# A change to a kernel

A Trainium2 kernel in raw Bass. Each change is traced through the code before it is run; then its result is given, and at the end why.

## The inputs

The reference program's inputs, by name, type and shape:

~~~text
x: float32 [2, 128, 256]
ctx_2048: float32 [2, 2048, 256]
mask_BxS2_bk0: bool [2, 2048]
L0_attn_in_proj_w: float32 [256, 1024]
L0_attn_conv_w: float32 [512, 1, 4]
L0_attn_conv_b: float32 [512]
L0_attn_x_proj_w: float32 [512, 160]
L0_attn_dt_proj_w: float32 [128, 512]
L0_attn_dt_proj_b: float32 [512]
L0_attn_out_proj_w: float32 [512, 256]
L0_attn_A_log: float32 [512, 16]
L0_attn_D_param: float32 [512]
L0_ffn_gate_w: float32 [16, 256]
L0_ffn_w13: float32 [16, 352, 256]
L0_ffn_w2: float32 [16, 256, 176]
L0_ffn_sw13: float32 [704, 256]
L0_ffn_sw2: float32 [256, 352]
~~~

## The kernel

This version passes the check below. Parts that the changes do not touch are left out, as marked.

~~~python
from contextlib import ExitStack
import concourse.bass as bass
from concourse import mybir
F32 = mybir.dt.float32
BF16 = mybir.dt.bfloat16
U8 = mybir.dt.uint8
ALU = mybir.AluOpType
ACT = mybir.ActivationFunctionType
AX = mybir.AxisListType
def build(nc, x, ctx_t, ctx_n, mask, in_w, chan, x_w, dt_w, out_w, gate_w, w13, w2, out):
    P = 128
    B, T, D = x.shape
    KEYS = ctx_n.shape[1]
    KD = D // P
    KB = KEYS // 512
    C = out_w.shape[0]
    CT = C // P
    R = dt_w.shape[0]
    N = (x_w.shape[1] - R) // 2
    TAPS = 4
    E = gate_w.shape[1]
    PAIRS = w13.shape[0]
    I = w13.shape[3] // 2
    TOPK = 6
    HC = [(0, P), (P, P), (2 * P, 2 * I - 2 * P)]
    SCALE = float(D) ** -0.5
    LN_EPS, RMS_EPS = 1e-5, 1e-6
    MASKED = -1e30
    NBC = 2 * N * T // 512
    with ExitStack() as ctx:
        def sb(name, shape, dt=F32):
            return ctx.enter_context(nc.sbuf_tensor(name, shape, dt))
        def psum(name, shape, dt=F32):
            return ctx.enter_context(nc.psum_tensor(name, shape, dt))
        def sem(name):
            return ctx.enter_context(nc.semaphore(name))
        work = psum("work", [P, 4, 512])
# ... lines 38 to 55 left out
        def ctxT_sb(b):
            return big[:, 2 * b * ctx_len:(2 * b + 1) * ctx_len].rearrange("p (c k) -> p c k", c=KD)
        def ctxN_sb(b):
            return big[:, (2 * b + 1) * ctx_len:(2 * b + 2) * ctx_len].rearrange("p (c d) -> p c d", d=D)
# ... lines 60 to 62 left out
        def w2_off(p):
            return w13_len + (PAIRS - 1 - p) * 3 * D
# ... lines 65 to 71 left out
        NCH = TAPS + 3 + N
        chan_sb = sb("chan_sb", [P, CT, NCH])
        half_sb = sb("half_sb", [P, CT, TAPS + 1])
        negA_sb = sb("negA_sb", [P, CT, N])
        ones_bf = sb("ones_bf", [1, P], BF16)
        ident = sb("ident", [P, P])
# ... lines 78 to 95 left out
        bc_sb = [bc0[:, :], probs[:, :, :].rearrange("p a k -> p (a k)")]
# ... lines 97 to 111 left out
        dt_sb = sb("dt_sb", [P, B, CT, T])
        dtu_sb = sb("dtu_sb", [P, B, CT, T])
        ss = sb("ss", [P, B, 3])
        sse = sb("sse", [P, B, 3])
        rr = sb("rr", [P, B, 3])
        dtn = sb("dtn", [P, R])
        dtT = sb("dtT", [P, T])
        bcn = sb("bcn", [P, 2, N])
        bcr = sb("bcr", [P, 2, N])
        parts = sb("parts", [P, 3, 2, N], BF16)
        partsT = sb("partsT", [3 * 2 * N, T], BF16)
        dA = sb("dA", [P, 2, N, T])
        st = sb("st", [P, 2, N, T])
        mask_u8 = st[0:1, 0].rearrange("p n t -> p (n t)")[:, 0:B * KEYS // 4].bitcast(U8)
        y_sb = sb("y_sb", [P, T])
        y2_sb = sb("y2_sb", [P, T])
        ffn_buf = sb("ffn_buf", [P, 8 * I + 6 * P])
        tg = ffn_buf[:, 0:4 * I].rearrange("p (k i) -> p k i", k=4)
        h_sb = ffn_buf[:, 4 * I:8 * I].rearrange("p (k i) -> p k i", k=2)
        hT = ffn_buf[:, 8 * I:8 * I + 6 * P].rearrange("p (k c) -> p k c", k=2)
        mask_sb = ffn_buf[0:1, 0:B * KEYS // 2].bitcast(BF16)
        nlg = sb("nlg", [P, B])
        ex = sb("ex", [P, E])
# ... lines 135 to 149 left out
        stored = sem("stored")
        s = {}
        for name in """zeroed ident_ready ident_bf_ready pick_half pick_ready mask_ready ones_ready consts_ready
                half_ready A_exp A_ready pads_ready dA0_ready
                scores_ready max4_done max_done nm_ready valid_ready probs_ready pT_psum pT_act pT_dve
                readout_ready sum_done rinv_done rvalid_ready x1_ready
                h_ready gate_ready hpad_ready tap0_done tap_done tanh_h u_ready tanh_g sg_ready
                xp_ready ss_ready sse_ready rr_ready dtn_ready bcn_ready part0 rest1 part1 part2
                dtT_psum dtT_ready partsT_psum partsT_ready z_psum z_ready abs_ready e_ready w_ready nc_ready
                ln_ready q_ready dt_ready dtu_ready bc_psum bc_even bc_odd y_psum
                dA_ready dBu_ready scan_done mulC_done y_ready y2_ready yg_ready
                op_ready x2_ready
                lg_ready nlg_ready ex_ready exr_ready sc_ready v8_ready v8s_ready tks_ready rep_ready chosen_ready
                tke_ready tkr_ready cw_ready cw_const sentinel
                gu_ready tg_ready t1_ready hf_ready tr_ready hT_ready w2_done fin_ready""".split():
            s[name] = sem(name)
        bn_done = [sem(f"bn_done{l}") for l in range(3)]
        var_ready = [sem(f"var_ready{l}") for l in range(3)]
        ve_ready = [sem(f"ve_ready{l}") for l in range(3)]
        rstd_ready = [sem(f"rstd_ready{l}") for l in range(3)]
        xn_ready = [sem(f"xn_ready{l}") for l in range(3)]
        xT_psum = [sem(f"xT_psum{l}") for l in range(3)]
        xT_ready = [sem(f"xT_ready{l}") for l in range(3)]
        on_pe = [True] * CT + [False] * CT
        def state_used(eng, k):
            if on_pe[k]:
                eng.wait_ge(s["y_psum"], sum(on_pe[:k + 1]))
            else:
                eng.wait_ge(s["y_ready"], k + 1 - sum(on_pe[:k + 1]))
        def bc_copied(eng, b, n):
            eng.wait_ge(s["bc_even"], NBC // 2 * b + (n + 1) // 2)
            if n > 1:
                eng.wait_ge(s["bc_odd"], NBC // 2 * b + n // 2)
        block = ctx.enter_context(nc.Block())
        @block.sync
        def _(sp):
            def load_ctx(b):
                src = ctx_t[b].rearrange("(c p) k -> p c k", p=P)
# ... lines 188 to 192 left out
                for j in range(2):
                    sp.dma_start(ctxN_sb(b)[:, j * half:(j + 1) * half, :],
                                 nat[:, j * half:(j + 1) * half, :]).then_inc(ld_ctxN[b][j], 16)
            sp.dma_start(x_sb[:, :, :], x.rearrange("b t d -> t b d")).then_inc(ld_x, 16)
            sp.dma_start(mask_u8[:, :], mask).then_inc(ld_mask, 16)
            load_ctx(0)
            sp.dma_start(inw_sb[:, :, :], in_w.rearrange("(c p) n -> p c n", p=P)).then_inc(ld_inw, 16)
# ... lines 200 to 231 left out
        def _(pool):
            g = nc.gpsimd
            g.memset(ident[:, :], 0.0).then_inc(s["zeroed"], 1)
            pool.wait_ge(s["zeroed"], 1)
            g.affine_select(out=ident[:, :], in_=ident[:, :], compare_op=ALU.not_equal, fill=1.0, base=0,
                            pattern=[[-1, P]], channel_multiplier=1).then_inc(s["ident_ready"], 1)
            g.memset(neghalf[:, :], -0.5).then_inc(s["consts_ready"], 1)
            pool.wait_ge(s["consts_ready"], 1)
            def rsqrt_var(l, b):
                pool.wait_ge(var_ready[l], b + 1)
                g.tensor_scalar(ve[:, b, l:l + 1], mv[:, b, l, 1:2], LN_EPS, None, ALU.add).then_inc(ve_ready[l], 1)
                pool.wait_ge(ve_ready[l], b + 1)
                g.tensor_tensor(rstd[:, b, l:l + 1], ve[:, b, l:l + 1], neghalf[:, 0:1],
                                ALU.pow).then_inc(rstd_ready[l], 1)
            def rsqrt_rms(b):
                pool.wait_ge(s["ss_ready"], 3 * (b + 1))
                g.tensor_scalar(sse[:, b, :], ss[:, b, :], RMS_EPS, None, ALU.add).then_inc(s["sse_ready"], 1)
                pool.wait_ge(s["sse_ready"], b + 1)
                g.tensor_tensor(rr[:, b, :], sse[:, b, :], neghalf[:, :], ALU.pow).then_inc(s["rr_ready"], 1)
            def inputs(b, i):
                if i == 0:
                    pool.wait_ge(s["dtu_ready"], b + 1)
                    bc_copied(pool, b, NBC // 2)
                k = CT * b + i
                if k >= 2:
                    state_used(pool, k - 2)
                bm = bc_sb[b][:, 0:N * T].rearrange("p (n t) -> p n t", n=N)
                g.tensor_tensor(st[:, k % 2], bm, dtu_sb[:, b, i:i + 1, :].to_broadcast([P, N, T]),
                                ALU.mult).then_inc(s["dBu_ready"], 1)
            rsqrt_var(0, 0)
            rsqrt_var(0, 1)
            rsqrt_var(1, 0)
            rsqrt_rms(0)
            rsqrt_var(1, 1)
            inputs(0, 0)
            inputs(0, 1)
            rsqrt_rms(1)
            inputs(0, 2)
            inputs(0, 3)
            inputs(1, 0)
            inputs(1, 1)
            rsqrt_var(2, 0)
            inputs(1, 2)
            inputs(1, 3)
            rsqrt_var(2, 1)
        @block.scalar
        def _(act):
            a = nc.scalar
            def xT_copy(l, b):
                act.wait_ge(xT_psum[l], b + 1)
                a.copy(xT_sb[:, b].rearrange("p c t -> p (c t)"), xt_ps[:, 0:D]).then_inc(xT_ready[l], 1)
            def softmax_exp(b):
                act.wait_ge(s["nm_ready"], b + 1)
                for j in range(KB):
                    a.activation(p_sb[:, j * 512:(j + 1) * 512], work[:, j, :], ACT.Exp, bias=nm[:, b:b + 1],
                                 scale=SCALE, accum_out=sum4[:, b, j:j + 1]).then_inc(s["probs_ready"], 1)
            def pT_copy(b, j):
                act.wait_ge(s["pT_psum"], KB * b + j + 1)
                a.copy(probs[:, 1, j * 512:(j + 1) * 512], work[:, j, :]).then_inc(s["pT_act"], 1)
            def gate_tanh(b):
                if b:
                    act.wait_ge(s["dt_ready"], b)
                act.wait_ge(s["gate_ready"], b + 1)
                a.activation(thg[:, :, :].rearrange("p c t -> p (c t)"), gate_ps[:, :], ACT.Tanh,
                             scale=0.5).then_inc(s["tanh_g"], 1)
            def conv_tanh(b):
                act.wait_ge(s["tap_done"], (TAPS - 1) * CT * (b + 1))
                a.activation(th[:, :, :], cg[:, :, :], ACT.Tanh).then_inc(s["tanh_h"], 1)
            def squares(b):
                act.wait_ge(s["xp_ready"], b + 1)
                for k, (lo, n) in enumerate([(0, R), (R, N), (R + N, N)]):
                    a.activation(z_sb[:, k, 0:n], xp_ps[:, lo:lo + n], ACT.Square, scale=float(n) ** -0.5,
                                 accum_out=ss[:, b, k:k + 1]).then_inc(s["ss_ready"], 1)
            def dt_side(b):
                act.wait_ge(s["dtT_psum"], b + 1)
                a.copy(dtT[:, :], dtT_ps).then_inc(s["dtT_ready"], 1)
            def softplus_exp(b):
                act.wait_ge(s["z_ready"], b + 1)
                a.activation(th[:, :, :], z_sb[:, :, :], ACT.Abs).then_inc(s["abs_ready"], 1)
                act.wait_ge(s["abs_ready"], b + 1)
                a.activation(thg[:, :, :], th[:, :, :], ACT.Exp, scale=-1.0).then_inc(s["e_ready"], 1)
            def softplus_ln(b):
                act.wait_ge(s["w_ready"], b + 1)
                a.activation(th[:, :, :], cg[:, :, :], ACT.Ln).then_inc(s["ln_ready"], 1)
            def bc_copy(b, j):
                act.wait_ge(s["bc_psum"], NBC * b + j + 1)
                a.copy(bc_sb[b][:, j * 512:(j + 1) * 512], bc_ps[j % 2][:, :])\
                    .then_inc(s["bc_odd" if j % 2 else "bc_even"], 1)
            def decays(b, i):
                k = CT * b + i
                if i == 0:
                    act.wait_ge(s["dt_ready"], b + 1)
                if k >= 2:
                    act.wait_ge(s["scan_done"], k - 1)
                for n in range(N):
                    last = a.activation(dA[:, k % 2, n, 1:T], dt_sb[:, b, i, 1:T], ACT.Exp,
                                        scale=negA_sb[:, i, n:n + 1])
                last.then_inc(s["dA_ready"], 1)
            def gate_exp(b):
                act.wait_ge(s["nlg_ready"], b + 1)
                a.activation(ex[:, :], lg_ps, ACT.Exp, bias=nlg[:, b:b + 1],
                             accum_out=exs[:, :]).then_inc(s["ex_ready"], 1)
            def ffn_tanh(b, p):
                for e in range(2):
                    k = 2 * (PAIRS * b + p) + e
                    act.wait_ge(s["gu_ready"], k + 1)
                    if k >= 4:
                        act.wait_ge(s["hf_ready"], k - 3)
                    a.activation(tg[:, k % 4, :], work[:, k % 4, 0:I], ACT.Tanh, scale=0.5).then_inc(s["tg_ready"], 1)
            def hT_copy(b, p):
                k = PAIRS * b + p
                act.wait_ge(s["tr_ready"], k + 1)
                if k >= 2:
                    act.wait_ge(s["w2_done"], k - 1)
                a.copy(hT[:, k % 2, 0:2 * P], tr_ps[:, 0:2 * P]).then_inc(s["hT_ready"], 1)
                m = HC[2][1]
                a.copy(hT[0:m, k % 2, 2 * P:3 * P], tr_ps[0:m, 2 * P:3 * P]).then_inc(s["hT_ready"], 1)
            xT_copy(0, 0)
            xT_copy(0, 1)
            softmax_exp(0)
            pT_copy(0, 0)
            pT_copy(0, 2)
            act.wait_ge(ld_chan, 16)
            a.activation(negA_sb[:, :, :], chan_sb[:, :, TAPS + 3:NCH], ACT.Exp).then_inc(s["A_exp"], 1)
            xT_copy(1, 0)
            gate_tanh(0)
            conv_tanh(0)
            softmax_exp(1)
            squares(0)
            dt_side(0)
            softplus_exp(0)
            pT_copy(1, 0)
            pT_copy(1, 2)
            softplus_ln(0)
            for j in (1, 3, 5):
                bc_copy(0, j)
            bc_copy(0, 7)
            act.wait_ge(s["A_ready"], 1)
            act.wait_ge(s["dA0_ready"], 2)
            decays(0, 0)
            xT_copy(1, 1)
            gate_tanh(1)
            decays(0, 1)
            conv_tanh(1)
            squares(1)
            dt_side(1)
            decays(0, 2)
            softplus_exp(1)
            softplus_ln(1)
            for j in range(NBC):
                bc_copy(1, j)
            decays(0, 3)
            decays(1, 0)
            xT_copy(2, 0)
            gate_exp(0)
            decays(1, 1)
            ffn_tanh(0, 0)
            for p in range(1, PAIRS):
                ffn_tanh(0, p)
                hT_copy(0, p - 1)
                if p in (2, 5):
                    decays(1, 2 + p // 5)
            hT_copy(0, PAIRS - 1)
            xT_copy(2, 1)
            gate_exp(1)
            ffn_tanh(1, 0)
            for p in range(1, PAIRS):
                ffn_tanh(1, p)
                hT_copy(1, p - 1)
            hT_copy(1, PAIRS - 1)
        @block.vector
        def _(dve):
# ... lines 404 to 408 left out
            def ln_apply(l, b, src):
# ... lines 410 to 412 left out
                v.tensor_scalar(xn_sb[:, b, :], src, mv[:, b, l, 0:1], rstd[:, b, l:l + 1],
                                ALU.subtract, ALU.mult).then_inc(xn_ready[l], 1)
            def bank_max(b, j):
                dve.wait_ge(s["scores_ready"], KB * b + j + 1)
                v.reduce_max(mx4[:, b, j:j + 1], work[:, j, :], AX.X).then_inc(s["max4_done"], 1)
            def row_max(b):
                dve.wait_ge(s["max4_done"], KB * (b + 1))
                v.reduce_max(mx[:, b:b + 1], mx4[:, b, :], AX.X).then_inc(s["max_done"], 1)
                dve.wait_ge(s["max_done"], b + 1)
                v.tensor_scalar(nm[:, b:b + 1], mx[:, b:b + 1], -SCALE, None, ALU.mult).then_inc(s["nm_ready"], 1)
                v.tensor_scalar(valid[:, b:b + 1], mx[:, b:b + 1], 0.1 * MASKED, None,
                                ALU.is_gt).then_inc(s["valid_ready"], 1)
            def pT_copy(b, j):
                dve.wait_ge(s["pT_psum"], KB * b + j + 1)
                v.tensor_copy(probs[:, 1, j * 512:(j + 1) * 512], work[:, j, :]).then_inc(s["pT_dve"], 1)
            def attn_sums(b):
                dve.wait_ge(s["probs_ready"], KB * (b + 1))
                v.reduce_sum(rsum[:, b:b + 1], sum4[:, b, :], AX.X).then_inc(s["sum_done"], 1)
                dve.wait_ge(s["sum_done"], b + 1)
                v.reciprocal(rinv[:, b:b + 1], rsum[:, b:b + 1]).then_inc(s["rinv_done"], 1)
                dve.wait_ge(s["rinv_done"], b + 1)
                dve.wait_ge(s["valid_ready"], b + 1)
                v.tensor_tensor(rvalid[:, b:b + 1], rinv[:, b:b + 1], valid[:, b:b + 1],
                                ALU.mult).then_inc(s["rvalid_ready"], 1)
            def residual1(b):
                dve.wait_ge(s["readout_ready"], b + 1)
                dve.wait_ge(s["rvalid_ready"], b + 1)
                v.scalar_tensor_tensor(out=x1_sb[:, b, :], in0=ro_ps, scalar=rvalid[:, b:b + 1],
                                       in1=x_sb[:, b, :], op0=ALU.mult, op1=ALU.add).then_inc(s["x1_ready"], 1)
                dve.wait_ge(s["x1_ready"], b + 1)
                ln_stats(1, b, x1_sb[:, b, :])
                ln_apply(1, b, x1_sb[:, b, :])
# ... lines 445 to 468 left out
            def normed(b):
                dve.wait_ge(s["rr_ready"], b + 1)
                v.tensor_scalar(dtn[:, :], xp_ps[:, 0:R], rr[:, b, 0:1], None, ALU.mult)\
                    .then_inc(s["dtn_ready"], 1)
                v.tensor_tensor(bcn[:, :, :], xp_ps[:, R:R + 2 * N].rearrange("p (a n) -> p a n", a=2),
                                rr[:, b, 1:3].unsqueeze(2).to_broadcast([P, 2, N]),
                                ALU.mult).then_inc(s["bcn_ready"], 1)
                dve.wait_ge(s["bcn_ready"], b + 1)
                v.tensor_copy(parts[:, 0], bcn[:, :, :]).then_inc(s["part0"], 1)
                dve.wait_ge(s["part0"], b + 1)
                v.tensor_tensor(bcr[:, :, :], bcn[:, :, :], parts[:, 0], ALU.subtract).then_inc(s["rest1"], 1)
                dve.wait_ge(s["rest1"], b + 1)
                v.tensor_copy(parts[:, 1], bcr[:, :, :]).then_inc(s["part1"], 1)
                dve.wait_ge(s["part1"], b + 1)
                v.tensor_tensor(parts[:, 2], bcr[:, :, :], parts[:, 1], ALU.subtract).then_inc(s["part2"], 1)
            def partsT_copy(b):
                dve.wait_ge(s["partsT_psum"], b + 1)
                v.tensor_copy(partsT[:, :], partsT_ps).then_inc(s["partsT_ready"], 1)
            def dt_bias(b):
                dve.wait_ge(s["z_psum"], b + 1)
                v.tensor_tensor(z_sb[:, :, :], z_ps[:, :].rearrange("p (c t) -> p c t", c=CT),
                                chan_sb[:, :, TAPS + 1:TAPS + 2].to_broadcast([P, CT, T]),
                                ALU.add).then_inc(s["z_ready"], 1)
            def bc_copy(b, j):
                dve.wait_ge(s["bc_psum"], NBC * b + j + 1)
                v.tensor_copy(bc_sb[b][:, j * 512:(j + 1) * 512], bc_ps[j % 2][:, :])\
                    .then_inc(s["bc_odd" if j % 2 else "bc_even"], 1)
            def softplus_w(b):
                dve.wait_ge(s["e_ready"], b + 1)
                v.tensor_scalar(cg[:, :, :], thg[:, :, :], 1.0, None, ALU.add).then_inc(s["w_ready"], 1)
                dve.wait_ge(s["w_ready"], b + 1)
                v.scalar_tensor_tensor(out=thg[:, :, :], in0=cg[:, :, :], scalar=-1.0, in1=thg[:, :, :],
                                       op0=ALU.add, op1=ALU.subtract).then_inc(s["nc_ready"], 1)
            def softplus_sum(b):
                dve.wait_ge(s["nc_ready"], b + 1)
                v.scalar_tensor_tensor(out=z_sb[:, :, :], in0=z_sb[:, :, :], scalar=0.0, in1=thg[:, :, :],
                                       op0=ALU.max, op1=ALU.subtract).then_inc(s["q_ready"], 1)
                dve.wait_ge(s["q_ready"], b + 1)
                dve.wait_ge(s["ln_ready"], b + 1)
                v.tensor_tensor(dt_sb[:, b], z_sb[:, :, :], th[:, :, :], ALU.add).then_inc(s["dt_ready"], 1)
                dve.wait_ge(s["dt_ready"], b + 1)
                v.tensor_tensor(dtu_sb[:, b], dt_sb[:, b], u_sb[:, b], ALU.mult).then_inc(s["dtu_ready"], 1)
            def scan(b, i):
                k = CT * b + i
                cm = bc_sb[b][:, N * T:2 * N * T]
                flat = st[:, k % 2].rearrange("p n t -> p (n t)")
                dve.wait_ge(s["dA_ready"], k + 1)
                dve.wait_ge(s["dBu_ready"], k + 1)
                v.tensor_tensor_scan(flat, dA[:, k % 2].rearrange("p n t -> p (n t)"), flat, 0.0,
                                     ALU.mult, ALU.add).then_inc(s["scan_done"], 1)
                dve.wait_ge(s["scan_done"], k + 1)
                if i == 0:
                    bc_copied(dve, b, NBC)
                v.tensor_tensor(flat, flat, cm, ALU.mult).then_inc(s["mulC_done"], 1)
                if not on_pe[k]:
                    dve.wait_ge(s["mulC_done"], k + 1)
                    dve.wait_ge(s["y2_ready"], k)
                    v.reduce_sum(y_sb[:, :], st[:, k % 2].rearrange("p n t -> p t n"), AX.X)\
                        .then_inc(s["y_ready"], 1)
            def gated(b, i):
                k = CT * b + i
                state_used(dve, k)
                if k:
                    dve.wait_ge(s["yg_ready"], k)
                v.scalar_tensor_tensor(out=y2_sb[:, :], in0=u_sb[:, b, i], scalar=chan_sb[:, i, TAPS + 2:TAPS + 3],
                                       in1=work[:, i, 0:T] if on_pe[k] else y_sb[:, :],
                                       op0=ALU.mult, op1=ALU.add).then_inc(s["y2_ready"], 1)
                dve.wait_ge(s["y2_ready"], k + 1)
                v.scalar_tensor_tensor(out=sg_sb[:, b, i], in0=y2_sb[:, :], scalar=0.5, in1=sg_sb[:, b, i],
                                       op0=ALU.mult, op1=ALU.mult).then_inc(s["yg_ready"], 1)
            def residual2(b):
                dve.wait_ge(s["op_ready"], b + 1)
                v.tensor_tensor(x2_sb[:, b, :], op_ps, x1_sb[:, b, :], ALU.add).then_inc(s["x2_ready"], 1)
                dve.wait_ge(s["x2_ready"], b + 1)
                ln_stats(2, b, x2_sb[:, b, :])
                ln_apply(2, b, x2_sb[:, b, :])
            def route(b):
                dve.wait_ge(s["lg_ready"], b + 1)
                v.tensor_reduce(nlg[:, b:b + 1], lg_ps, AX.X, ALU.max, negate=True).then_inc(s["nlg_ready"], 1)
                dve.wait_ge(s["ex_ready"], b + 1)
                v.reciprocal(exr[:, :], exs[:, :]).then_inc(s["exr_ready"], 1)
                dve.wait_ge(s["exr_ready"], b + 1)
                v.tensor_scalar(sc[:, 0:E], ex[:, :], exr[:, 0:1], None, ALU.mult).then_inc(s["sc_ready"], 1)
                dve.wait_ge(s["sc_ready"], b + 1)
                v.max(v8[:, :], sc[:, :]).then_inc(s["v8_ready"], 1)
                dve.wait_ge(s["v8_ready"], b + 1)
                v.reduce_sum(tks[:, :], v8[:, 0:TOPK], AX.X).then_inc(s["tks_ready"], 1)
                v.tensor_copy(v8[:, TOPK:8], sc[:, E:E + 2]).then_inc(s["v8s_ready"], 1)
                dve.wait_ge(s["v8s_ready"], b + 1)
                v.match_replace(out=rep[:, :], in_to_replace=v8[:, :], in_values=sc[:, :],
                                imm_value=0.0).then_inc(s["rep_ready"], 1)
                dve.wait_ge(s["tks_ready"], b + 1)
                v.tensor_scalar(tke[:, :], tks[:, :], 1e-20, None, ALU.add).then_inc(s["tke_ready"], 1)
                dve.wait_ge(s["tke_ready"], b + 1)
                v.reciprocal(tkr[:, :], tke[:, :]).then_inc(s["tkr_ready"], 1)
                dve.wait_ge(s["rep_ready"], b + 1)
                v.tensor_tensor(chosen[:, :], sc[:, 0:E], rep[:, 0:E], ALU.subtract).then_inc(s["chosen_ready"], 1)
                dve.wait_ge(s["chosen_ready"], b + 1)
                dve.wait_ge(s["tkr_ready"], b + 1)
                v.tensor_scalar(cw[:, b, 0:E], chosen[:, :], tkr[:, 0:1], 0.5, ALU.mult, ALU.mult)\
                    .then_inc(s["cw_ready"], 1)
            def ffn_h(b, p):
                if p == 0:
                    dve.wait_ge(s["cw_ready"], b + 1)
                k0 = 2 * (PAIRS * b + p)
                for k in (k0, k0 + 1):
                    dve.wait_ge(s["tg_ready"], k + 1)
                    v.scalar_tensor_tensor(out=tg[:, k % 4, :], in0=tg[:, k % 4, :], scalar=1.0,
                                           in1=work[:, k % 4, 0:I], op0=ALU.add, op1=ALU.mult)\
                        .then_inc(s["t1_ready"], 1)
                if k0 >= 4:
                    dve.wait_ge(s["tr_ready"], k0 // 2 - 1)
                for k in (k0, k0 + 1):
                    e = k - k0
                    dve.wait_ge(s["t1_ready"], k + 1)
                    v.scalar_tensor_tensor(out=h_sb[:, (k0 // 2) % 2, e * I:(e + 1) * I], in0=tg[:, k % 4, :],
                                           scalar=cw[:, b, 2 * p + e:2 * p + e + 1],
                                           in1=work[:, k % 4, I:2 * I], op0=ALU.mult, op1=ALU.mult)\
                        .then_inc(s["hf_ready"], 1)
            def finish(b):
                dve.wait_ge(s["w2_done"], PAIRS * (b + 1))
                v.tensor_tensor(fin_sb[:, b, :], acc_ps[:, b * D:(b + 1) * D], x2_sb[:, b, :],
                                ALU.add).then_inc(s["fin_ready"], 1)
            v.memset(ones_bf[:, :], 1.0).then_inc(s["ones_ready"], 1)
            v.memset(hpad[:, :, 0:TAPS - 1], 0.0).then_inc(s["pads_ready"], 1)
            for k in range(2):
                v.memset(dA[:, k, :, 0:1], 0.0).then_inc(s["dA0_ready"], 1)
            v.memset(cw[:, :, E:E + 2], 0.5).then_inc(s["cw_const"], 1)
            v.memset(sc[:, E:E + 1], -1.0).then_inc(s["sentinel"], 1)
            v.memset(sc[:, E + 1:E + 2], -2.0).then_inc(s["sentinel"], 1)
            dve.wait_ge(ld_x, 16)
            ln_stats(0, 0, x_sb[:, 0, :])
            ln_stats(0, 1, x_sb[:, 1, :])
            ln_apply(0, 0, x_sb[:, 0, :])
            ln_apply(0, 1, x_sb[:, 1, :])
            dve.wait_ge(ld_mask, 16)
            for b in range(B):
                v.tensor_scalar(mask_sb[:, b * KEYS:(b + 1) * KEYS], mask_u8[:, b * KEYS:(b + 1) * KEYS],
                                1.0, -MASKED, ALU.subtract, ALU.mult).then_inc(s["mask_ready"], 1)
            dve.wait_ge(s["ident_ready"], 1)
            v.tensor_copy(ident_bf[:, :], ident[:, :]).then_inc(s["ident_bf_ready"], 1)
            Q = 2 * N
            v.tensor_tensor(tmp_pick[:, :], ident[0:3 * Q, 0:Q], ident[0:3 * Q, Q:2 * Q],
                            ALU.add).then_inc(s["pick_half"], 1)
            dve.wait_ge(s["pick_half"], 1)
            v.tensor_tensor(pick[:, :], tmp_pick[:, :], ident[0:3 * Q, 2 * Q:3 * Q],
                            ALU.add).then_inc(s["pick_ready"], 1)
            for j in range(KB):
                bank_max(0, j)
# ... lines 618 to 624 left out
            dve.wait_ge(s["A_exp"], 1)
            v.tensor_scalar(negA_sb[:, :, :], negA_sb[:, :, :], -1.0, None, ALU.mult).then_inc(s["A_ready"], 1)
            residual1(0)
            bank_max(1, 0)
            bank_max(1, 1)
            dve.wait_ge(s["half_ready"], 1)
            dve.wait_ge(s["pads_ready"], 1)
            conv(0)
            bank_max(1, 2)
            bank_max(1, 3)
            row_max(1)
            normed(0)
            partsT_copy(0)
            dt_bias(0)
            pT_copy(1, 1)
            bc_copy(0, 0)
            softplus_w(0)
            bc_copy(0, 2)
            softplus_sum(0)
            bc_copy(0, 4)
            bc_copy(0, 6)
            pT_copy(1, 3)
            attn_sums(1)
            residual1(1)
            scan(0, 0)
            conv(1)
            gated(0, 0)
            normed(1)
            partsT_copy(1)
            scan(0, 1)
            dt_bias(1)
            softplus_w(1)
            softplus_sum(1)
            gated(0, 1)
            scan(0, 2)
            gated(0, 2)
            scan(0, 3)
            gated(0, 3)
            residual2(0)
            dve.wait_ge(s["sentinel"], 2)
            dve.wait_ge(s["cw_const"], 1)
            route(0)
            for i in range(CT):
                ffn_h(0, 2 * i)
                scan(1, i)
                gated(1, i)
                ffn_h(0, 2 * i + 1)
            for p in range(2 * CT, PAIRS):
                ffn_h(0, p)
            residual2(1)
            finish(0)
            route(1)
            for p in range(PAIRS):
                ffn_h(1, p)
            finish(1)
        @block.tensor
        def _(pe):
            t_ = nc.tensor
            def xT(l, b):
# ... lines 684 to 686 left out
                for c in range(KD):
                    last = t_.transpose(xt_ps[:, c * P:(c + 1) * P], xn_sb[:, b, c * P:(c + 1) * P], ident[:, :])
                last.then_inc(xT_psum[l], 1)
            def scores(b, j):
                if j == 0:
                    pe.wait_ge(xT_ready[0], b + 1)
                if b:
                    pe.wait_ge(s["pT_dve" if j % 2 else "pT_act"], KB // 2 * (b - 1) + j // 2 + 1)
                pe.wait_ge(ld_ctxT[b][j], 16)
                for c in range(KD):
                    t_.matmul(work[:, j, :], xT_sb[:, b, c, :], ctxT_sb(b)[:, c, j * 512:(j + 1) * 512],
                              start=(c == 0), stop=False)
                if j == 0:
                    pe.wait_ge(s["mask_ready"], b + 1)
                    pe.wait_ge(s["ones_ready"], 1)
                lo = b * KEYS + j * 512
                t_.matmul(work[:, j, :], ones_bf[:, :], mask_sb[:, lo:lo + 512],
                          start=False, stop=True).then_inc(s["scores_ready"], 1)
            def transposes(b, j):
                pe.wait_ge(s["probs_ready"], KB * b + j + 1)
                for c in range(4):
                    lo = j * 512 + c * P
                    last = t_.transpose(work[:, j, c * P:(c + 1) * P], p_sb[:, lo:lo + P], ident[:, :])
                last.then_inc(s["pT_psum"], 1)
            def readout(b, c0, n):
                if c0 == 0 and b:
                    pe.wait_ge(s["x1_ready"], b)
                for c in range(c0, c0 + n):
                    j = c // 4
                    if c % 4 == 0:
                        pe.wait_ge(s["pT_dve" if j % 2 else "pT_act"], KB // 2 * b + j // 2 + 1)
                        pe.wait_ge(ld_ctxN[b][j // 2], 16)
                    last = t_.matmul(ro_ps, pT_sb[:, c, :], ctxN_sb(b)[:, c, :],
                                     start=(c == 0), stop=(c == 4 * KB - 1))
                if c0 + n == 4 * KB:
                    last.then_inc(s["readout_ready"], 1)
            def in_proj(b):
                xT(1, b)
                pe.wait_ge(xT_ready[1], b + 1)
                pe.wait_ge(ld_inw, 16)
                if b:
                    bc_copied(pe, b - 1, NBC)
                for half, dst, ready in ((0, h_ps, "h_ready"), (1, gate_ps, "gate_ready")):
                    for i in range(CT):
                        for c in range(KD):
                            lo = half * C + i * P
                            last = t_.matmul(dst[:, i * T:(i + 1) * T], inw_sb[:, c, lo:lo + P],
                                             xT_sb[:, b, c, :], start=(c == 0), stop=(c == KD - 1))
                    last.then_inc(s[ready], 1)
            def x_proj(b):
                if not b:
                    pe.wait_ge(xT_ready[0], B)
                pe.wait_ge(s["u_ready"], b + 1)
                pe.wait_ge(ld_xw, 16)
                for i in range(CT):
                    last = t_.matmul(xp_ps, u_sb[:, b, i, :], xw_sb[:, i, :], start=(i == 0), stop=(i == CT - 1))
                last.then_inc(s["xp_ready"], 1)
            def turn(b):
                pe.wait_ge(s["dtn_ready"], b + 1)
                pe.wait_ge(s["sg_ready"], b + 1)
                t_.transpose(dtT_ps, dtn[:, :], ident[:, :]).then_inc(s["dtT_psum"], 1)
                pe.wait_ge(s["part2"], b + 1)
                pe.wait_ge(s["ident_bf_ready"], 1)
                pe.wait_ge(s["dtT_ready"], b + 1)
                t_.transpose(partsT_ps, parts[:, :, :, :].rearrange("p a b n -> p (a b n)"),
                             ident_bf[:, :]).then_inc(s["partsT_psum"], 1)
            def dt_proj(b):
                pe.wait_ge(s["dtT_ready"], b + 1)
                pe.wait_ge(ld_dtw, 16)
                for i in range(CT):
                    last = t_.matmul(z_ps[:, i * T:(i + 1) * T], dtw_sb[:, i * P:(i + 1) * P], dtT[:, :],
                                     start=True, stop=True)
                last.then_inc(s["z_psum"], 1)
            def spread(b, j):
                if j == 0:
                    pe.wait_ge(s["partsT_ready"], b + 1)
                    pe.wait_ge(s["pick_ready"], 1)
                if j == 1:
                    pe.wait_ge(s["z_ready"], b + 1)
                if j >= 2:
                    pe.wait_ge(s["bc_odd" if j % 2 else "bc_even"], NBC // 2 * b + j // 2)
                for q in range(4):
                    n = 4 * j + q
                    last = t_.matmul(bc_ps[j % 2][:, q * T:(q + 1) * T],
                                     pick[:, n:n + 1].to_broadcast([3 * 2 * N, P]), partsT[:, :],
                                     start=True, stop=True)
                last.then_inc(s["bc_psum"], 1)
            def sum_states(b, i):
                k = CT * b + i
                pe.wait_ge(s["mulC_done"], k + 1)
                for n in range(N):
                    last = t_.matmul(work[:, i, 0:T], ident[:, :], st[:, k % 2, n, :],
                                     start=(n == 0), stop=(n == N - 1))
                last.then_inc(s["y_psum"], 1)
            def out_proj(b):
                pe.wait_ge(s["yg_ready"], CT * (b + 1))
                pe.wait_ge(s["x1_ready"], B)
                pe.wait_ge(ld_outw, 16)
                for i in range(CT):
                    last = t_.matmul(op_ps, sg_sb[:, b, i, :], outw_sb[:, i, :], start=(i == 0), stop=(i == CT - 1))
                last.then_inc(s["op_ready"], 1)
            def router(b):
                xT(2, b)
                pe.wait_ge(xT_ready[2], b + 1)
                pe.wait_ge(ld_gw, 16)
                for c in range(KD):
                    last = t_.matmul(lg_ps, xT_sb[:, b, c, :], gw_sb[:, c, :], start=(c == 0), stop=(c == KD - 1))
                last.then_inc(s["lg_ready"], 1)
            def gate_up(b, p, *es):
                pe.wait_ge(ld_ffn[p], 48)
                for e in es or range(2):
                    k = 2 * (PAIRS * b + p) + e
                    if k >= 4:
                        pe.wait_ge(s["hf_ready"], k - 3)
                    else:
                        pe.wait_ge(s["yg_ready"], CT)
                    for c in range(KD):
                        last = t_.matmul(work[:, k % 4, 0:2 * I], xT_sb[:, b, c, :], w13_sb(p)[:, c, e, :],
                                         start=(c == 0), stop=(c == KD - 1))
                    last.then_inc(s["gu_ready"], 1)
            def turn_h(b, p):
# ... lines 808 to 811 left out
                for c, (lo, m) in enumerate(HC):
                    last = t_.transpose(tr_ps[0:m, c * P:c * P + T], h_sb[:, k % 2, lo:lo + m], ident[:, :])
                last.then_inc(s["tr_ready"], 1)
            def down(b, p):
                k = PAIRS * b + p
# ... lines 817 to 820 left out
                for c, (lo, m) in enumerate(HC):
                    last = t_.matmul(acc_ps[:, b * D:(b + 1) * D], hT[0:m, k % 2, c * P:(c + 1) * P],
                                     w2_sb(p)[0:m, c, :], start=(p == 0 and c == 0),
                                     stop=(p == PAIRS - 1 and c == 2))
                last.then_inc(s["w2_done"], 1)
            xT(0, 0)
            scores(0, 0)
# ... lines 828 to 830 left out
            for j in range(KB):
                transposes(0, j)
            readout(0, 0, 4 * KB)
            scores(1, 0)
            scores(1, 1)
            in_proj(0)
            scores(1, 2)
            scores(1, 3)
            x_proj(0)
            turn(0)
            for j in range(KB):
                transposes(1, j)
            dt_proj(0)
            for j in range(NBC):
                spread(0, j)
                readout(1, 2 * j, 2)
            in_proj(1)
            sum_states(0, 0)
            x_proj(1)
            turn(1)
            dt_proj(1)
            sum_states(0, 1)
            for j in range(NBC):
                spread(1, j)
            sum_states(0, 2)
            sum_states(0, 3)
            out_proj(0)
            router(0)
            gate_up(0, 0)
            for p in range(1, PAIRS):
                gate_up(0, p, 0)
                turn_h(0, p - 1)
                gate_up(0, p, 1)
                down(0, p - 1)
            turn_h(0, PAIRS - 1)
# ... lines 866 to 876 left out
def kernel(**inputs):
# ... lines 878 to 881 left out
    C = a["L0_attn_out_proj_w"].shape[0]
# ... lines 883 to 887 left out
    I = I2 // 2
# ... lines 889 to 899 left out
    args = [nc.dram_tensor(f"in_{k}", v.shape, mybir.dt.from_np(v.dtype), kind="ExternalInput").ap()
            for k, v in arrays.items()]
    out = nc.dram_tensor("out_0", a["x"].shape, F32, kind="ExternalOutput").ap()
# ... lines 903 to 906 left out
~~~

## The check

Each version is built for the chip and then run in the instruction-level simulator with its race detector on. The run must end, and the outputs must be finite and agree with the reference within bounds. A version can fail by a data race, a semaphore race, a deadlock, NaN or inf, wrong values, a read of memory that it has not written, or a refusal by the build. The simulator fills memory that was never written with NaN and refuses most reads of bytes that still belong to an earlier tile. The race detector takes semaphore waits and drains, with what follows from them, as order. Queue order serves between TensorE's matmuls and transposes, except in the row-tile case below; on another engine it does not order a compute instruction's write after an earlier compute instruction's read, whatever the distance. It also counts as data races, when nothing orders them, two engines on one PSUM bank and 32-partition quadrant, reads included; two matmuls from different row tiles of one tiling mode into one bank and quadrant; and two Pool instructions in which different Q7 cores both read or both write the same 16 partitions, the cores being counted from each operand's start partition. A wait on an engine's compute instruction covers its earlier compute instructions. Most reads of SBUF or PSUM bytes last written under another tensor's name are refused, padding included.

## Change 1, to the kernel above

~~~diff
--- before.py
+++ after.py
@@ -120,9 +120,10 @@
         bcr = sb("bcr", [P, 2, N])
         parts = sb("parts", [P, 3, 2, N], BF16)
         partsT = sb("partsT", [3 * 2 * N, T], BF16)
-        dA = sb("dA", [P, 2, N, T])
-        st = sb("st", [P, 2, N, T])
-        mask_u8 = st[0:1, 0].rearrange("p n t -> p (n t)")[:, 0:B * KEYS // 4].bitcast(U8)
+        NH = N // 2
+        dA = sb("dA", [P, 4, NH, T])
+        st = sb("st", [P, 4, NH, T])
+        mask_u8 = st[0:1, 0:2].rearrange("p k n t -> p (k n t)")[:, 0:B * KEYS // 4].bitcast(U8)
         y_sb = sb("y_sb", [P, T])
         y2_sb = sb("y2_sb", [P, T])
         ffn_buf = sb("ffn_buf", [P, 8 * I + 6 * P])
@@ -156,7 +157,7 @@
                 h_ready gate_ready hpad_ready tap0_done tap_done tanh_h u_ready tanh_g sg_ready
                 xp_ready ss_ready sse_ready rr_ready dtn_ready bcn_ready part0 rest1 part1 part2
                 dtT_psum dtT_ready partsT_psum partsT_ready z_psum z_ready abs_ready e_ready w_ready nc_ready
-                ln_ready q_ready dt_ready dtu_ready bc_psum bc_even bc_odd y_psum
+                ln_ready q_ready dt_ready dtu_ready bc_psum bc_even bc_odd y_psum folded
                 dA_ready dBu_ready scan_done mulC_done y_ready y2_ready yg_ready
                 op_ready x2_ready
                 lg_ready nlg_ready ex_ready exr_ready sc_ready v8_ready v8s_ready tks_ready rep_ready chosen_ready
@@ -170,12 +171,14 @@
         xn_ready = [sem(f"xn_ready{l}") for l in range(3)]
         xT_psum = [sem(f"xT_psum{l}") for l in range(3)]
         xT_ready = [sem(f"xT_ready{l}") for l in range(3)]
-        on_pe = [True] * CT + [False] * CT
-        def state_used(eng, k):
-            if on_pe[k]:
-                eng.wait_ge(s["y_psum"], sum(on_pe[:k + 1]))
+        def state_used(eng, m):
+            k = m // 2
+            if k < CT:
+                eng.wait_ge(s["y_psum"], m + 1)
+            elif m % 2:
+                eng.wait_ge(s["folded"], k - CT + 1)
             else:
-                eng.wait_ge(s["y_ready"], k + 1 - sum(on_pe[:k + 1]))
+                eng.wait_ge(s["y_ready"], k - CT + 1)
         def bc_copied(eng, b, n):
             eng.wait_ge(s["bc_even"], NBC // 2 * b + (n + 1) // 2)
             if n > 1:
@@ -248,31 +251,40 @@
                 g.tensor_scalar(sse[:, b, :], ss[:, b, :], RMS_EPS, None, ALU.add).then_inc(s["sse_ready"], 1)
                 pool.wait_ge(s["sse_ready"], b + 1)
                 g.tensor_tensor(rr[:, b, :], sse[:, b, :], neghalf[:, :], ALU.pow).then_inc(s["rr_ready"], 1)
-            def inputs(b, i):
-                if i == 0:
+            def inputs(b, i, half):
+                if i == 0 and half == 0:
                     pool.wait_ge(s["dtu_ready"], b + 1)
                     bc_copied(pool, b, NBC // 2)
-                k = CT * b + i
-                if k >= 2:
-                    state_used(pool, k - 2)
-                bm = bc_sb[b][:, 0:N * T].rearrange("p (n t) -> p n t", n=N)
-                g.tensor_tensor(st[:, k % 2], bm, dtu_sb[:, b, i:i + 1, :].to_broadcast([P, N, T]),
+                m = 2 * (CT * b + i) + half
+                if m >= 4:
+                    state_used(pool, m - 4)
+                bm = bc_sb[b][:, half * NH * T:(half + 1) * NH * T].rearrange("p (n t) -> p n t", n=NH)
+                g.tensor_tensor(st[:, m % 4], bm, dtu_sb[:, b, i:i + 1, :].to_broadcast([P, NH, T]),
                                 ALU.mult).then_inc(s["dBu_ready"], 1)
+            def fold(i):
+                m = 2 * (CT + i)
+                pool.wait_ge(s["mulC_done"], m + 2)
+                g.tensor_tensor(st[:, m % 4], st[:, m % 4], st[:, (m + 1) % 4], ALU.add).then_inc(s["folded"], 1)
             rsqrt_var(0, 0)
             rsqrt_var(0, 1)
             rsqrt_var(1, 0)
             rsqrt_rms(0)
+            inputs(0, 0, 0)
+            inputs(0, 0, 1)
             rsqrt_var(1, 1)
-            inputs(0, 0)
-            inputs(0, 1)
+            inputs(0, 1, 0)
+            inputs(0, 1, 1)
             rsqrt_rms(1)
-            inputs(0, 2)
-            inputs(0, 3)
-            inputs(1, 0)
-            inputs(1, 1)
+            for m in range(4, 8):
+                inputs(0, m // 2, m % 2)
+            inputs(1, 0, 0)
+            inputs(1, 0, 1)
             rsqrt_var(2, 0)
-            inputs(1, 2)
-            inputs(1, 3)
+            for i in range(1, CT):
+                inputs(1, i, 0)
+                inputs(1, i, 1)
+                fold(i - 1)
+            fold(CT - 1)
             rsqrt_var(2, 1)
         @block.scalar
         def _(act):
@@ -317,15 +329,16 @@
                 act.wait_ge(s["bc_psum"], NBC * b + j + 1)
                 a.copy(bc_sb[b][:, j * 512:(j + 1) * 512], bc_ps[j % 2][:, :])\
                     .then_inc(s["bc_odd" if j % 2 else "bc_even"], 1)
-            def decays(b, i):
-                k = CT * b + i
-                if i == 0:
+            def decays(b, i, half):
+                m = 2 * (CT * b + i) + half
+                if m % (2 * CT) == 0:
                     act.wait_ge(s["dt_ready"], b + 1)
-                if k >= 2:
-                    act.wait_ge(s["scan_done"], k - 1)
-                for n in range(N):
-                    last = a.activation(dA[:, k % 2, n, 1:T], dt_sb[:, b, i, 1:T], ACT.Exp,
-                                        scale=negA_sb[:, i, n:n + 1])
+                if m >= 4:
+                    act.wait_ge(s["scan_done"], m - 3)
+                for n in range(NH):
+                    nn = half * NH + n
+                    last = a.activation(dA[:, m % 4, n, 1:T], dt_sb[:, b, i, 1:T], ACT.Exp,
+                                        scale=negA_sb[:, i, nn:nn + 1])
                 last.then_inc(s["dA_ready"], 1)
             def gate_exp(b):
                 act.wait_ge(s["nlg_ready"], b + 1)
@@ -357,40 +370,50 @@
             gate_tanh(0)
             conv_tanh(0)
             softmax_exp(1)
+            pT_copy(1, 0)
+            pT_copy(1, 2)
             squares(0)
+            a.preload_act_table_set("natural_log_exp_and_others")
             dt_side(0)
             softplus_exp(0)
-            pT_copy(1, 0)
-            pT_copy(1, 2)
             softplus_ln(0)
-            for j in (1, 3, 5):
-                bc_copy(0, j)
+            bc_copy(0, 1)
+            bc_copy(0, 3)
+            act.wait_ge(s["A_ready"], 1)
+            act.wait_ge(s["dA0_ready"], 4)
+            decays(0, 0, 0)
+            bc_copy(0, 5)
             bc_copy(0, 7)
-            act.wait_ge(s["A_ready"], 1)
-            act.wait_ge(s["dA0_ready"], 2)
-            decays(0, 0)
+            decays(0, 0, 1)
             xT_copy(1, 1)
+            decays(0, 1, 0)
             gate_tanh(1)
-            decays(0, 1)
+            decays(0, 1, 1)
             conv_tanh(1)
             squares(1)
+            decays(0, 2, 0)
             dt_side(1)
-            decays(0, 2)
+            a.preload_act_table_set("natural_log_exp_and_others")
+            decays(0, 2, 1)
             softplus_exp(1)
             softplus_ln(1)
-            for j in range(NBC):
+            decays(0, 3, 0)
+            for j in range(4):
                 bc_copy(1, j)
-            decays(0, 3)
-            decays(1, 0)
+            decays(0, 3, 1)
+            for j in range(4, NBC):
+                bc_copy(1, j)
+            decays(1, 0, 0)
+            decays(1, 0, 1)
             xT_copy(2, 0)
             gate_exp(0)
-            decays(1, 1)
+            decays(1, 1, 0)
             ffn_tanh(0, 0)
             for p in range(1, PAIRS):
                 ffn_tanh(0, p)
                 hT_copy(0, p - 1)
-                if p in (2, 5):
-                    decays(1, 2 + p // 5)
+                if p <= 5:
+                    decays(1, (p + 2) // 2, p % 2)
             hT_copy(0, PAIRS - 1)
             xT_copy(2, 1)
             gate_exp(1)
@@ -508,30 +531,31 @@
                 v.tensor_tensor(dt_sb[:, b], z_sb[:, :, :], th[:, :, :], ALU.add).then_inc(s["dt_ready"], 1)
                 dve.wait_ge(s["dt_ready"], b + 1)
                 v.tensor_tensor(dtu_sb[:, b], dt_sb[:, b], u_sb[:, b], ALU.mult).then_inc(s["dtu_ready"], 1)
-            def scan(b, i):
-                k = CT * b + i
-                cm = bc_sb[b][:, N * T:2 * N * T]
-                flat = st[:, k % 2].rearrange("p n t -> p (n t)")
-                dve.wait_ge(s["dA_ready"], k + 1)
-                dve.wait_ge(s["dBu_ready"], k + 1)
-                v.tensor_tensor_scan(flat, dA[:, k % 2].rearrange("p n t -> p (n t)"), flat, 0.0,
+            def scan(b, i, half):
+                m = 2 * (CT * b + i) + half
+                lo = (N + half * NH) * T
+                flat = st[:, m % 4].rearrange("p n t -> p (n t)")
+                dve.wait_ge(s["dA_ready"], m + 1)
+                dve.wait_ge(s["dBu_ready"], m + 1)
+                v.tensor_tensor_scan(flat, dA[:, m % 4].rearrange("p n t -> p (n t)"), flat, 0.0,
                                      ALU.mult, ALU.add).then_inc(s["scan_done"], 1)
-                dve.wait_ge(s["scan_done"], k + 1)
-                if i == 0:
+                dve.wait_ge(s["scan_done"], m + 1)
+                if i == 0 and half == 0:
                     bc_copied(dve, b, NBC)
-                v.tensor_tensor(flat, flat, cm, ALU.mult).then_inc(s["mulC_done"], 1)
-                if not on_pe[k]:
-                    dve.wait_ge(s["mulC_done"], k + 1)
-                    dve.wait_ge(s["y2_ready"], k)
-                    v.reduce_sum(y_sb[:, :], st[:, k % 2].rearrange("p n t -> p t n"), AX.X)\
-                        .then_inc(s["y_ready"], 1)
+                v.tensor_tensor(flat, flat, bc_sb[b][:, lo:lo + NH * T], ALU.mult).then_inc(s["mulC_done"], 1)
+            def sum_folded(i):
+                k = CT + i
+                dve.wait_ge(s["folded"], i + 1)
+                dve.wait_ge(s["y2_ready"], k)
+                v.reduce_sum(y_sb[:, :], st[:, 2 * k % 4].rearrange("p n t -> p t n"), AX.X)\
+                    .then_inc(s["y_ready"], 1)
             def gated(b, i):
                 k = CT * b + i
-                state_used(dve, k)
+                state_used(dve, 2 * k + 1 - b)
                 if k:
                     dve.wait_ge(s["yg_ready"], k)
                 v.scalar_tensor_tensor(out=y2_sb[:, :], in0=u_sb[:, b, i], scalar=chan_sb[:, i, TAPS + 2:TAPS + 3],
-                                       in1=work[:, i, 0:T] if on_pe[k] else y_sb[:, :],
+                                       in1=y_sb[:, :] if b else work[:, i, 0:T],
                                        op0=ALU.mult, op1=ALU.add).then_inc(s["y2_ready"], 1)
                 dve.wait_ge(s["y2_ready"], k + 1)
                 v.scalar_tensor_tensor(out=sg_sb[:, b, i], in0=y2_sb[:, :], scalar=0.5, in1=sg_sb[:, b, i],
@@ -591,7 +615,7 @@
                                 ALU.add).then_inc(s["fin_ready"], 1)
             v.memset(ones_bf[:, :], 1.0).then_inc(s["ones_ready"], 1)
             v.memset(hpad[:, :, 0:TAPS - 1], 0.0).then_inc(s["pads_ready"], 1)
-            for k in range(2):
+            for k in range(4):
                 v.memset(dA[:, k, :, 0:1], 0.0).then_inc(s["dA0_ready"], 1)
             v.memset(cw[:, :, E:E + 2], 0.5).then_inc(s["cw_const"], 1)
             v.memset(sc[:, E:E + 1], -1.0).then_inc(s["sentinel"], 1)
@@ -633,42 +657,51 @@
             bank_max(1, 2)
             bank_max(1, 3)
             row_max(1)
+            pT_copy(1, 1)
+            pT_copy(1, 3)
             normed(0)
             partsT_copy(0)
             dt_bias(0)
-            pT_copy(1, 1)
+            softplus_w(0)
             bc_copy(0, 0)
-            softplus_w(0)
+            softplus_sum(0)
             bc_copy(0, 2)
-            softplus_sum(0)
+            attn_sums(1)
             bc_copy(0, 4)
             bc_copy(0, 6)
-            pT_copy(1, 3)
-            attn_sums(1)
+            scan(0, 0, 0)
             residual1(1)
-            scan(0, 0)
+            scan(0, 0, 1)
             conv(1)
+            scan(0, 1, 0)
             gated(0, 0)
             normed(1)
             partsT_copy(1)
-            scan(0, 1)
+            scan(0, 1, 1)
             dt_bias(1)
+            scan(0, 2, 0)
+            gated(0, 1)
             softplus_w(1)
             softplus_sum(1)
-            gated(0, 1)
-            scan(0, 2)
+            scan(0, 2, 1)
+            scan(0, 3, 0)
             gated(0, 2)
-            scan(0, 3)
+            scan(0, 3, 1)
             gated(0, 3)
             residual2(0)
+            scan(1, 0, 0)
             dve.wait_ge(s["sentinel"], 2)
             dve.wait_ge(s["cw_const"], 1)
             route(0)
-            for i in range(CT):
-                ffn_h(0, 2 * i)
-                scan(1, i)
-                gated(1, i)
-                ffn_h(0, 2 * i + 1)
+            for p in range(2 * CT):
+                ffn_h(0, p)
+                if p < 2 * CT - 1:
+                    scan(1, (p + 1) // 2, (p + 1) % 2)
+                if p >= 2 and p % 2 == 0:
+                    sum_folded(p // 2 - 1)
+                    gated(1, p // 2 - 1)
+            sum_folded(CT - 1)
+            gated(1, CT - 1)
             for p in range(2 * CT, PAIRS):
                 ffn_h(0, p)
             residual2(1)
@@ -771,12 +804,11 @@
                                      pick[:, n:n + 1].to_broadcast([3 * 2 * N, P]), partsT[:, :],
                                      start=True, stop=True)
                 last.then_inc(s["bc_psum"], 1)
-            def sum_states(b, i):
-                k = CT * b + i
-                pe.wait_ge(s["mulC_done"], k + 1)
-                for n in range(N):
-                    last = t_.matmul(work[:, i, 0:T], ident[:, :], st[:, k % 2, n, :],
-                                     start=(n == 0), stop=(n == N - 1))
+            def sum_states(m):
+                pe.wait_ge(s["mulC_done"], m + 1)
+                for n in range(NH):
+                    last = t_.matmul(work[:, m // 2, 0:T], ident[:, :], st[:, m % 4, n, :],
+                                     start=(m % 2 == 0 and n == 0), stop=(m % 2 == 1 and n == NH - 1))
                 last.then_inc(s["y_psum"], 1)
             def out_proj(b):
                 pe.wait_ge(s["yg_ready"], CT * (b + 1))
@@ -837,23 +869,28 @@
             scores(1, 2)
             scores(1, 3)
             x_proj(0)
-            turn(0)
             for j in range(KB):
                 transposes(1, j)
+            turn(0)
             dt_proj(0)
             for j in range(NBC):
                 spread(0, j)
                 readout(1, 2 * j, 2)
             in_proj(1)
-            sum_states(0, 0)
+            sum_states(0)
+            sum_states(1)
             x_proj(1)
+            sum_states(2)
             turn(1)
             dt_proj(1)
-            sum_states(0, 1)
+            sum_states(3)
+            sum_states(4)
             for j in range(NBC):
                 spread(1, j)
-            sum_states(0, 2)
-            sum_states(0, 3)
+                if j == 3:
+                    sum_states(5)
+            sum_states(6)
+            sum_states(7)
             out_proj(0)
             router(0)
             gate_up(0, 0)
~~~

### Trace

1. The diff in order.
 - `dA` and `st` become four half slots `[P, 4, NH, T]`, and `mask_u8` is redrawn over `st[0:1, 0:2]`.
 - New semaphore `folded`; `on_pe` goes; `state_used` counts halves `m`.
 - Pool: `inputs` per half, new `fold`, new issue order.
 - ACT: `decays` per half; `pT_copy(1, ·)` ahead of `squares(0)`; two `preload_act_table_set`; bc copies and decays interleaved.
 - DVE: `scan` per half, new `sum_folded`, `gated` reads `y_sb` when b=1, four dA memsets, new order.
 - PE: `sum_states(m)` accumulates a bank over two calls; `turn(0)` follows `transposes(1, ·)`.

2. Sizes. The bc copies use j = 0..7, so NBC=8 and, with T=128, N=16 and NH=8. CT=4 follows from `sum_states(0, 3)` being the last call, and KB=4. `dA` and `st` keep their bytes. Does `mask_u8` move? It takes 1024 floats of a contiguous 2048 from the start of `st`, which is the same range as before, all in slot 0. Pool first writes slot 0 after `dtu_ready` ≥ 1, a DVE instruction later than the mask reads, so the wait covers them.

3. Slot reuse in `st`. For m=4..11, `state_used(pool, m - 4)` waits `y_psum` ≥ m-3, so PE has read the slot's old half. m=12 goes to slot 0: `state_used(8)` has k=4, even, and waits `y_ready` ≥ 1, the reduce of `st[:, 2 * k % 4]` = slot 0. m=13 goes to slot 1: `folded` ≥ 1, the fold that read slot 1. m=14 waits `y_ready` ≥ 2 (slot 2) and m=15 waits `folded` ≥ 2 (slot 3). Every overwrite has a wait on its last reader.

4. `fold(i)`: m=8+2i, `pool.wait_ge(s["mulC_done"], m + 2)`. For i=0 that is 10, so halves 8 and 9 are multiplied. Could Pool cores or SBUF ports make it illegal? All operands start at partition 0, so each core keeps its own 16 partitions, and no PSUM is named. The output equals in0 element for element. The sum of the two halves followed by an 8-term reduce equals the old 16-term sum apart from rounding.

5. `dA` reuse: `scan_done` ≥ m-3 means scan m-4 has finished. m=4 needs 1, m=15 needs 12. Column 0 is zeroed by four memsets, and `act.wait_ge(s["dA0_ready"], 4)` stands ahead of the first decay, so `scan` inherits that order through `dA_ready`. Index: `nn = half * NH + n` selects the right decay row, and `bm` and `lo` select matching columns of B and C.

6. PSUM groups. `sum_states(2)` opens bank 1 with start, `turn(1)` and `dt_proj(1)` follow, then `sum_states(3)` goes on. Does anything clear its bits between? The Trainium skill's PSUM page says a starting matmul clears its whole bank in the quadrants written. `dtT_ps`, `partsT_ps` and `z_ps` are defined in left-out lines. Their waits (`sg_ready`, `dtT_ready`, the `z_ready` wait in `spread`) indicate the gate and bc banks, separate from `work`. `gated(0, i)` calls `state_used(dve, 2k+1)`, so `y_psum` ≥ 2k+2 and both calls are done; k=3 needs 8. Bank 0 was last read by the pT copies, which `readout(1)` waited for earlier on PE.

7. Deadlock, start of b=1's attention. ACT `pT_copy(1, 0)` now precedes `squares(0)` and needs `transposes(1, 0)`. PE runs that ahead of `turn(0)`, after `x_proj(0)`, which needs `u_ready` from `conv(0)`, earlier on DVE. `softmax_exp(1)` needs `row_max(1)`, also earlier than the DVE pT copies. No cycle here; with the old PE order there would have been one.

8. Deadlock, bc copies of b=0. `spread(0, 7)` needs `bc_odd` ≥ 3, copy 5, which follows `decays(0, 0, 0)` on ACT, which needs `dt_ready` 1. DVE gives that in `softplus_sum(0)` after copy 0, without needing copy 5. `scan(0, 0, 0)` needs all eight copies; copy 7 follows 5, and DVE has done 6 already. Pool's half 1 uses columns up to 2047, covered by `bc_copied(pool, b, 4)`: even ≥ 2, odd ≥ 2.

9. Middle of b=0. Pool: halves 0, 1, `rsqrt_var(1, 1)`, 2, 3, `rsqrt_rms(1)`. DVE runs `residual1(1)` after scan 0, whose statistic Pool reaches without needing anything later. `conv(1)` may wait on ACT's tanh, which comes after decays 2 and 3; those have no slot wait. `normed(1)` needs `squares(1)`, from `x_proj(1)`, which follows `sum_states(1)` needing `mulC_done` 2, already given. `gated(0, 1)` needs `y_psum` 4, and `sum_states(3)` follows `dt_proj(1)`, which needs only `normed(1)` and `dt_side(1)`. `decays(0, 2, 0)` ahead of `dt_side(1)` needs `scan_done` 1. `gated(0, 2)` needs `y_psum` 6: `sum_states(5)` follows `spread(1, 3)`, which needs ACT's `bc_copy(1, 1)`, after `decays(0, 3, 0)` with `scan_done` 3. All are earlier.

10. b=1 loop. DVE scan 8 precedes `route(0)`: dA 9 comes before `xT_copy(2, 0)` on ACT, and dBu 9 before `rsqrt_var(2, 0)`, with `y_psum` 5. Then p=0 scans 9, p=1 10, p=2 11 followed by `sum_folded(0)`. Pool reaches `fold(0)` after half 11 (`y_psum` ≥ 8) and finds `mulC_done` ≥ 10. p=3 scans 12, whose dBu needs `y_ready` 1, just given, and whose dA comes on ACT at p=2. p=4 scans 13 and folds 1; p=6 scans 15 and folds 2 at `mulC_done` 14; after p=7, `sum_folded(3)` needs 16. ACT's p=5 decays half 15 on `scan_done` 12, given after `ffn_h(0, 2)`. `out_proj(1)` is left out, but nothing printed lets it precede `turn_h(0, PAIRS - 1)`.

11. `y_sb`: `sum_folded` waits `y2_ready` ≥ k, so the earlier `gated` has read it. `gated(1, i)` calls `state_used(dve, 2k)`, even, giving `y_ready` ≥ i+1. `folded`, `y_ready` and `y_psum` each have one incrementing engine. `bc_sb[1]` is `probs`: its copies wait on `bc_psum` above 8, after `readout(1)` in PE order.

12. `normed(1)` overwrites `dtn` and `bcn`: `rr_ready` 2 descends from `x_proj(1)`, after `turn(0)` and its `part2` wait. `th`, `thg` and `z_sb` are protected by the `dt_ready` wait in `gate_tanh(1)`, still ahead of `conv_tanh(1)` and `squares(1)`.

13. Does `preload_act_table_set` build? The set name is one the Trainium skill's ScalarE page lists, with exp and ln in one load, and it names cheap functions such as copy as filler. The builder's method itself is not visible, so a small risk stays open.

14. Forecast: the riskiest new access is Pool rewriting slots 0 to 3 during b=1, closed by the `y_ready` and `folded` branches of `state_used`. No wait cycle, unordered pair or wrong index was found. A pass is expected, with residual doubt over left-out lines and the preload call.

Verdict before the run: it passes the check (chance of passing: 87 in 100).

### Result

The version passed the check.

## Why change 1 passed

A near version deadlocked:

~~~text
DeadlockException: Deadlock detected!
simulate(): machine quiescent with 21 timeline(s) still parked — deadlock:
  core 0 I-102: parked on SemWait { wait: SyncWait { sync_type: semaphore, id: 226, ant_name: Some("fin_ready"), wait_mode: sem_ge_imm, wait_value: Some(1), wait_reg: None }, receive_overhead_ns: 0 }
  core 0 I-132: parked on SemWait { wait: SyncWait { sync_type: semaphore, id: 231, ant_name: Some("var_ready1"), wait_mode: sem_ge_imm, wait_value: Some(2), wait_reg: None }, receive_overhead_ns: 35 }
[cut]
~~~

From that version to this one:

~~~diff
--- before.py
+++ after.py
@@ -270,7 +270,9 @@
             rsqrt_var(1, 0)
             rsqrt_rms(0)
+            inputs(0, 0, 0)
+            inputs(0, 0, 1)
             rsqrt_var(1, 1)
-            for m in range(4):
-                inputs(0, m // 2, m % 2)
+            inputs(0, 1, 0)
+            inputs(0, 1, 1)
             rsqrt_rms(1)
             for m in range(4, 8):
~~~

The easiest break is Pool's issue order. Change 1 moves `scan(0, 0, 0)` ahead of `residual1(1)` on DVE, where the old `scan(0, 0)` came after it. That scan waits `dve.wait_ge(s["dBu_ready"], m + 1)`, so for `dBu_ready` ≥ 1, which Pool gives in `inputs(0, 0, 0)`. In the near version Pool first runs `rsqrt_var(1, 1)`, with `pool.wait_ge(var_ready[l], b + 1)`: `var_ready1` ≥ 2. That count comes, as the names show, from `ln_stats(1, b, ...)` inside `residual1(1)`, behind the scan. DVE waits for Pool and Pool for DVE.

The message fits: I-132 is parked on `var_ready1` with wait_value 2, likely Pool's wait. I-102, on `fin_ready`, likely only waits for the end. DVE's own park is cut from the message.

Here `inputs(0, 0, 0)` stands before `rsqrt_var(1, 1)`. It needs `dtu_ready` ≥ 1 and `bc_copied(pool, b, NBC // 2)`, that is `bc_even` and `bc_odd` ≥ 2, all met before DVE's scan. `inputs(0, 0, 1)` adds no wait, since m = 1 is below 4. Moving only the first half was not run. The rule, that an engine's queue stops at an unmet wait, comes from the code and the message.

On a chip. No chip run of this version is shown, and a pass in the simulator leaves that open.

The trace in hindsight. Step 9 decided it: it lists "halves 0, 1, `rsqrt_var(1, 1)`, 2, 3" and finds the statistic reached "without needing anything later", which holds. It closes the place in one sentence without spelling out the cycle that the other order makes, and step 14 names slot rewriting in `st` as the riskiest access instead.

Step 6 rested on left-out definitions of `dtT_ps`, `partsT_ps` and `z_ps`; step 10 on the left-out end of the PE program; step 13 on an unseen builder method. The result settles these three doubts for the check: the preload builds, the banks do not clash and the order ends.

To carry over. When a change moves a consumer earlier on one engine, as `scan(0, 0, 0)` ahead of `residual1(1)`, check that its producer on the other engine does not stand behind a wait that only the instructions now after the consumer can meet.
